# A change to a kernel

A Trainium2 kernel in raw Bass. Each change is traced through the code before it is run; then its result is given, and at the end why.

## The inputs

From the reference program:

~~~python
kernel_name = 'mk_prb_d1_jaxref_r4_b363d1'
_drawn_inputs = setup_inputs
def setup_inputs(seed: int=0):
    np.random.seed(seed)
    _w = jnp.asarray
    def _L0_attn_setup():
        import jax, jax.numpy as jnp
        import numpy as np
        BSZ, L, D, N = (2, 512, 256, 16)
        key = jax.random.key(seed)
        ks = jax.random.split(key, 6)
        x = jax.random.normal(ks[0], (BSZ, L, D), dtype=jnp.float32)
        A = -0.5 - 0.5 * jax.random.uniform(ks[1], (D, N), dtype=jnp.float32)
        s = 1.0 / np.sqrt(D)
        W_delta = jax.random.normal(ks[2], (D, D), dtype=jnp.float32) * s
        delta_bias = jnp.zeros((D,), dtype=jnp.float32)
        W_B = jax.random.normal(ks[3], (D * N, D), dtype=jnp.float32) * s
        W_C = jax.random.normal(ks[4], (D * N, D), dtype=jnp.float32) * s
        return {'x': x, 'A': A, 'W_delta': W_delta, 'delta_bias': delta_bias, 'W_B': W_B, 'W_C': W_C}
    _L0_attn_in = _L0_attn_setup()
    def _L0_ffn_setup():
        import jax, jax.numpy as jnp
        import numpy as np
        E = 8
        K = 2
        D = 256
        P = 1024
        key = jax.random.key(seed)
        ks = jax.random.split(key, 8)
        s = lambda fan_in: 1.0 / np.sqrt(fan_in)
        x = jax.random.normal(ks[0], (2, 512, D), dtype=jnp.float32)
        W1 = jax.random.normal(ks[1], (E, D, P), dtype=jnp.float32) * s(D)
        b1 = jax.random.normal(ks[2], (E, P), dtype=jnp.float32) * 0.01
        W2 = jax.random.normal(ks[3], (E, P, D), dtype=jnp.float32) * s(P)
        b2 = jax.random.normal(ks[4], (E, D), dtype=jnp.float32) * 0.01
        Wr = jax.random.normal(ks[5], (D, E), dtype=jnp.float32) * s(D)
        br = jax.random.normal(ks[6], (E,), dtype=jnp.float32) * 0.01
        return {'x': x, 'W1': W1, 'b1': b1, 'W2': W2, 'b2': b2, 'Wr': Wr, 'br': br}
    _L0_ffn_in = _L0_ffn_setup()
    _d = {'L0_attn_x': _L0_attn_in['x'], 'L0_attn_A': _L0_attn_in['A'], 'L0_attn_W_delta': _L0_attn_in['W_delta'], 'L0_attn_delta_bias': _L0_attn_in['delta_bias'], 'L0_attn_W_B': _L0_attn_in['W_B'], 'L0_attn_W_C': _L0_attn_in['W_C'], 'L0_ffn_W1': _L0_ffn_in['W1'], 'L0_ffn_b1': _L0_ffn_in['b1'], 'L0_ffn_W2': _L0_ffn_in['W2'], 'L0_ffn_b2': _L0_ffn_in['b2'], 'L0_ffn_Wr': _L0_ffn_in['Wr'], 'L0_ffn_br': _L0_ffn_in['br']}
    _x0 = _d['L0_attn_x']
    _d['L0_attn_x'] = jax.random.normal(jax.random.fold_in(jax.random.key(seed), 1), (2, 2048, 256), dtype=_x0.dtype)
    del _x0
    return _d
def setup_inputs(seed=0):
    import zlib
    import numpy as np
    out = dict(_drawn_inputs(seed))
    spreads = {'L0_attn_delta_bias': (0.0, 0.1)}
    factors = {'L0_ffn_b1': 38.052, 'L0_ffn_b2': 25.632, 'L0_ffn_br': 5.714}
    for name, (base, spread) in spreads.items():
        noise = np.random.default_rng([zlib.crc32(name.encode()), seed]).standard_normal(out[name].shape)
        drawn = base * np.exp(spread * noise) if base else spread * noise
        out[name] = jnp.asarray(drawn.astype(out[name].dtype))
    for name, factor in factors.items():
        out[name] = (out[name] * factor).astype(out[name].dtype)
    return out
~~~

## The kernel

This version passes the check below. Parts that the changes do not touch are left out, as marked.

~~~python
from contextlib import ExitStack
import concourse.bass as bass
import concourse.mybir as mybir
from concourse.alu_op_type import AluOpType as ALU
F32 = mybir.dt.float32
F16 = mybir.dt.float16
I32 = mybir.dt.int32
U32 = mybir.dt.uint32
ACT = mybir.ActivationFunctionType
AX = mybir.AxisListType
P = 128
B, L, D = 2, 2048, 256
T = B * L
N = 16
E = 8
F = 1024
KC = D // P
FC = F // P
NT = T // P
CH = 512
CT = CH // P
NCH = T // CH
RCH = L // CH
EPS = 1e-5
WSCALE = 64.0
BT = 256
BS = BT // P
NBLK = 2 * T // BT + E - 1
NSLOT = NBLK * BT
MAXB = T // BT
BIG = 3.0e38
TILES = KC * N
PIECE = 1024
NPIECE = 4
META = 4
class Chain:
    def __init__(self, eng, sem):
        self.eng, self.sem, self.n = eng, sem, 0
# ... lines 39 to 42 left out
def project_z(nc, keep, out, c, done):
    for hf in range(KC):
        k = 0
        for kc in range(KC):
            for a, b in ((0, 0), (0, 1), (1, 0)):
                k += 1
                ins = nc.tensor.matmul(out[hf][:], keep["Wd"][:, a, kc, hf * P:(hf + 1) * P],
                                       keep["xT"][:, bass.ds(c, 1), b, kc, :].squeeze(1),
                                       start=(k == 1), stop=(k == 3 * KC))
    ins.then_inc(done, 1)
def softplus_parts(nc, act, keep, src, z_ready, z_count, chain, chain_at, taken, ln_done):
    act.wait_ge(z_ready, z_count)
    for hf in range(KC):
        bias = keep["dbias"][:, hf:hf + 1]
        nc.scalar.activation(keep["zt"][:, hf], src[hf][:], ACT.Abs, scale=1.0 / WSCALE, bias=bias).then_inc(chain, 1)
        ins = nc.scalar.activation(keep["rel"][:, hf], src[hf][:], ACT.Relu, scale=1.0 / WSCALE, bias=bias)
# ... lines 59 to 63 left out
    nc.scalar.activation(keep["zt"][:], keep["zt"][:], ACT.Ln, bias=1.0).then_inc(ln_done, 1)
def prologue(nc, io, keep, banks, ctx):
    def sb(name, shape, dt):
        return ctx.enter_context(nc.sbuf_tensor(name, shape, dt))
    def sem(name):
        return ctx.enter_context(nc.semaphore(name))
    GN = 2
    GW = GN * D
    NG = N // GN
# ... lines 73 to 75 left out
    xcur = sb("xcur", [P, 2, CT, D], F32)
    stWd = sb("stWd", [P, KC, D], F32)
# ... lines 78 to 85 left out
    var = sb("var", [P, NT], F32)
    ident, ident16 = keep["ident"], keep["ident16"]
    ones = sb("ones", [P, P], F16)
    tri = sb("tri", [P, P], F16)
    rev = sb("rev", [P, E], F32)
# ... lines 91 to 97 stand in the diff
    b_in = [sem("b_in0"), sem("b_in1")]
    c_in = [sem("c_in0"), sem("c_in1")]
    XP = 4
    x_in = [sem(f"x_in{k}") for k in range(XP)]
    consts = sem("consts")
    zero_set = sem("zero_set")
# ... lines 104 to 128 left out
    wb_v = io["WBT"].rearrange("(c p) m -> p c m", p=P)
    wc_v = io["WCT"].rearrange("(c p) m -> p c m", p=P)
# ... lines 131 to 141 left out
    before = sb("before", [P, E], F32)
# ... lines 143 to 146 left out
    cmpe = sb("cmpe", [P, NBLK, E], F32)
    slotf = sb("slotf", [P, 2, NT], F32)
    ebf = sb("ebf", [P, NBLK], F32)
    def xt_at(part, kc, i, par, lo=0, n=CH):
        return xT[:, bass.ds(i * 2 + par, 1), part, kc, lo:lo + n].squeeze(1)
    def row_at(part, i, par):
        return rows[:, bass.ds(i * (2 * CT) + par * CT, CT), part, :]
    def turned_parts(par, kc):
        return banks[par * KC + kc][:].bitcast(F16).rearrange("p (b t) -> p b t", b=2)
    block = ctx.enter_context(nc.Block())
    @block.sync
    def _(sp):
        for k in range(XP):
            tiles = slice(k * NT // XP, (k + 1) * NT // XP)
            sp.dma_start(xall[:, tiles, 0:D], io["x_tok"][:, tiles, :]).then_inc(x_in[k], 16)
        sp.dma_start(stWd[:], io["WdT"].rearrange("(c p) m -> p c m", p=P)).then_inc(small_in, 16)
        sp.dma_start(stWr[:], io["Wr"].rearrange("(c p) m -> p c m", p=P)).then_inc(small_in, 16)
        sp.dma_start(brb[:], io["br"].partition_broadcast(P)).then_inc(small_in, 16)
        sp.dma_start(keep["A"][:], io["A"].rearrange("(h p) n -> p h n", p=P)).then_inc(small_in, 16)
        sp.dma_start(keep["dbias"][:], io["dbias"]).then_inc(small_in, 16)
        with sp.Fori(0, NG // 2) as i:
            for par in range(2):
                at = i * (2 * GW) + par * GW
                sp.wait_ge(b_lo, i * 2 + (par + 1))
# ... lines 171 to 180 stand in the diff
        pool.sem_inc(row_lo, 2)
        nc.gpsimd.memset(zero[:], 0.0).then_inc(zero_set, 1)
        nc.gpsimd.memset(ident[:], 0.0)
        nc.gpsimd.memset(tri[:], 1.0)
        nc.gpsimd.memset(ones[:], 1.0)
# ... lines 186 to 195 left out
        nc.gpsimd.iota(blk[:], pattern=[[1, NBLK]], base=0, channel_multiplier=0,
                       allow_small_or_imprecise_dtypes=True)
        nc.gpsimd.iota(xall[:, :, D], pattern=[[P, NT]], base=1, channel_multiplier=1,
# ... lines 199 to 206 left out
        def c_low(i):
            for par in range(2):
                pool.wait_ge(c_hi, i * 2 + (par + 1))
                at = i * (2 * GW) + par * GW
                nc.gpsimd.tensor_tensor(WC[:, 1, :, bass.ds(at, GW)], stC[:, par], WC[:, 0, :, bass.ds(at, GW)],
# ... lines 212 to 218 left out
        nc.gpsimd.tensor_tensor(dcur[:], rel[:], zt[:], ALU.add).then_inc(delta_ready, 1)
        pool.wait_ge(delta_ready, 1)
    @block.scalar
    def _(act):
        act.wait_ge(small_in, 80)
        nc.scalar.activation(stWd[:], stWd[:], ACT.Copy, scale=WSCALE).then_inc(act_chain, 1)
        nc.scalar.activation(stWr[:], stWr[:], ACT.Copy, scale=WSCALE).then_inc(act_chain, 1)
# ... lines 226 to 231 stand in the diff
            at = i * (2 * GW) + par * GW
            act.wait_ge(b_in[par], i * 16 + 16)
            nc.scalar.activation(WB[:, 0, :, bass.ds(at, GW)], stB[:, par], ACT.Copy, scale=WSCALE).then_inc(b_hi, 1)
            act.wait_ge(c_in[par], i * 16 + 16)
            nc.scalar.activation(stC[:, par], stC[:, par], ACT.Copy, scale=WSCALE).then_inc(c_scaled, 1)
            act.wait_ge(c_scaled, i * 2 + (par + 1))
            nc.scalar.activation(WC[:, 0, :, bass.ds(at, GW)], stC[:, par], ACT.Copy).then_inc(c_hi, 1)
        def high_rows(i):
            for par in range(2):
                act.wait_ge(xn_ready, i * 2 + (par + 1))
                nc.scalar.activation(row_at(0, i, par), xcur[:, par], ACT.Copy).then_inc(row_hi, 1)
        def weights_and_copy(i, ahead):
# ... lines 244 to 247 left out
            act.wait_ge(xt_ready, i * (2 * KC) + 1)
            nc.scalar.activation(xt_at(slice(0, 2), 0, i, 0), turned_parts(0, 0), ACT.Copy).then_inc(xt_done[0][0], 1)
        act.sem_inc(xt_done[0][0], 1)
        high_rows(0)
        with act.Fori(0, NCH // 2 - 1) as i:
# ... lines 253 to 258 stand in the diff
    def _(dve):
        v = nc.vector
        dve.sem_inc(b_lo, 2)
        for par, kc in ((0, 1), (1, 0), (1, 1)):
            dve.sem_inc(xt_done[par][kc], 1)
        for k in range(XP):
            dve.wait_ge(x_in[k], 16)
            with dve.Fori(k * NT // XP // 4, (k + 1) * NT // XP // 4) as i:
                for q in range(4):
                    one = bass.ds(i * 4 + q, 1)
                    v.bn_stats(stats[:, one, :].rearrange("p a b -> p (a b)"),
                               xall[:, one, 0:D].rearrange("p a b -> p (a b)")).then_inc(stat_chain, 1)
# ... lines 271 to 274 left out
        ch.run(v.tensor_tensor(mean[:], m_e, m_o, ALU.add))
        ch.run(v.tensor_scalar(mean[:], mean[:], 0.5, None, ALU.mult))
        ch.run(v.tensor_tensor(std[:], m_e, m_o, ALU.subtract))
        ch.run(v.scalar_tensor_tensor(std[:], std[:], 0.25, std[:], ALU.mult, ALU.mult))
        ch.run(v.tensor_tensor(var[:], q_e, q_o, ALU.add))
        ch.run(v.scalar_tensor_tensor(var[:], var[:], 1.0 / D, std[:], ALU.mult, ALU.add))
        ch.run(v.tensor_scalar(var[:], var[:], EPS, None, ALU.add))
# ... lines 282 to 284 left out
        ch.run(v.tensor_tensor(std[:], rstd[:], rstd[:], ALU.mult))
        ch.run(v.tensor_tensor(std[:], std[:], var[:], ALU.mult))
        ch.run(v.tensor_scalar(std[:], std[:], -0.5, 1.5, ALU.mult, ALU.add))
        ch.run(v.tensor_tensor(rstd[:], rstd[:], std[:], ALU.mult))
# ... lines 289 to 292 left out
        def normalise(i):
            for par in range(2):
                dve.wait_ge(row_lo, i * 2 + (par + 1))
                for q in range(CT):
                    t = i * (2 * CT) + (par * CT + q)
                    ins = v.tensor_scalar(xcur[:, par, q, :], xall[:, bass.ds(t, 1), 0:D].rearrange("p a b -> p (a b)"),
                                          mean[:, bass.ds(t, 1)], rstd[:, bass.ds(t, 1)],
                                          ALU.subtract, ALU.mult)
                ins.then_inc(xn_ready, 1)
        def weights_and_copy(i, ahead):
            for par in range(2):
                at = i * (2 * GW) + par * GW
                dve.wait_ge(b_hi, i * 2 + (par + 1))
                v.scalar_tensor_tensor(WB[:, 1, :, bass.ds(at, GW)], stB[:, par], WSCALE, WB[:, 0, :, bass.ds(at, GW)],
                                       ALU.mult, ALU.subtract).then_inc(b_lo, 1)
            if ahead:
                normalise(i + 1)
            for par, kc in ((0, 1), (1, 0), (1, 1)):
                dve.wait_ge(xt_ready, i * (2 * KC) + (par * KC + kc + 1))
                v.tensor_scalar(xt_at(slice(0, 2), kc, i, par), turned_parts(par, kc), 1.0, None,
                                ALU.mult).then_inc(xt_done[par][kc], 1)
# ... lines 314 to 319 left out
        def per_token(ap):
            return ap.unsqueeze(2).broadcast_to([P, NT, E])
        def per_expert(ap):
            return ap.unsqueeze(1).broadcast_to([P, NT, E])
        sc_ps = banks[6][:, 0:NT * E].rearrange("p (i e) -> p i e", e=E)
        ch.run(v.scalar_tensor_tensor(sc[:], sc_ps, 1.0 / WSCALE, per_expert(brb[:]), ALU.mult, ALU.add))
        for k, oh in ((0, oh1), (1, oh2)):
            ch.run(v.tensor_reduce(mx[:, k, :], sc[:], AX.X, ALU.max))
            ch.run(v.tensor_tensor(tmp[:], sc[:], per_token(mx[:, k, :]), ALU.is_equal))
            ch.run(v.tensor_tensor(tmp[:], tmp[:], per_expert(rev[:]), ALU.mult))
            ch.run(v.tensor_reduce(top[:], tmp[:], AX.X, ALU.max))
            ch.run(v.tensor_tensor(oh[:], per_expert(rev[:]), per_token(top[:]), ALU.is_equal))
            if k == 0:
                ch.run(v.scalar_tensor_tensor(sc[:], oh[:], -BIG, sc[:], ALU.mult, ALU.add))
        ch.run(v.tensor_tensor(keep["w"][:, 0, :], mx[:, 1, :], mx[:, 0, :], ALU.subtract))
        dve.sem_inc(gap_ready, 1)
        ch.run(v.tensor_tensor(M[:].rearrange("p e i -> p i e"), oh1[:], oh2[:], ALU.add))
        ch.run(v.tensor_tensor_scan(cs[:].rearrange("p e i -> p (e i)"), one_r[:], M[:].rearrange("p e i -> p (e i)"),
                                    0.0, ALU.mult, ALU.add))
        last = cs[:, :, NT - 1]
        ch.run(v.memset(before[:, 0:1], 0.0))
        ch.run(v.tensor_copy(before[:, 1:E], cs[:, 0:E - 1, NT - 1]))
        ch.run(v.tensor_tensor(rowc[:], last, before[:], ALU.subtract))
# ... lines 343 to 345 left out
        earlier, total = banks[7][:, 0:E], banks[7][:, E:2 * E]
        ch.run(v.tensor_tensor(cmpb[:], total.unsqueeze(2).broadcast_to([P, E, MAXB]),
                               thr[:].unsqueeze(1).broadcast_to([P, E, MAXB]), ALU.is_gt))
        ch.run(v.tensor_reduce(nblk[:], cmpb[:], AX.X, ALU.add))
        ch.run(v.tensor_scalar(nblk[:], nblk[:], 1.0, None, ALU.max))
        ch.run(v.tensor_tensor_scan(endb[:], one_r[:, 0:E], nblk[:], 0.0, ALU.mult, ALU.add))
        ch.run(v.tensor_tensor(off[:], endb[:], nblk[:], ALU.subtract))
        ch.run(v.scalar_tensor_tensor(off[:], off[:], float(BT), earlier, ALU.mult, ALU.add))
        ch.run(v.tensor_tensor(off[:], off[:], before[:], ALU.subtract))
        ch.run(v.tensor_tensor(cs[:], cs[:], off[:].unsqueeze(2).broadcast_to([P, E, NT]), ALU.add))
        for k, oh in ((0, oh1), (1, oh2)):
            ch.run(v.tensor_tensor(tmp[:], oh[:], cs[:].rearrange("p e i -> p i e"), ALU.mult))
            ch.run(v.tensor_reduce(slotf[:, k, :], tmp[:], AX.X, ALU.add))
        ch.run(v.tensor_copy(keep["slot"][:], slotf[:]))
        ch.run(v.tensor_copy(xall[:, :, D + 1], slotf[:, 0, :]))
        ch.run(v.tensor_tensor(cmpe[:], endb[:].unsqueeze(1).broadcast_to([P, NBLK, E]),
                               blk[:].unsqueeze(2).broadcast_to([P, NBLK, E]), ALU.is_le))
        ch.run(v.tensor_reduce(ebf[:], cmpe[:], AX.X, ALU.add))
        ch.run(v.tensor_scalar(keep["eblk"][:], ebf[:], float(E - 1), None, ALU.min))
        dve.wait_ge(gap_exp, 1)
        ch.run(v.tensor_scalar(top[:], keep["w"][:, 1, :], 1.0, None, ALU.add))
        ch.run(v.reciprocal(keep["w"][:, 0, :], top[:]))
        ch.run(v.tensor_tensor(keep["w"][:, 1, :], keep["w"][:, 1, :], keep["w"][:, 0, :], ALU.mult))
        ch.run(v.tensor_copy(xall[:, :, D + 2], keep["w"][:, 0, :]))
        ch.run(v.tensor_tensor(xall[:, :, D + 3], keep["w"][:, 1, :], keep["w"][:, 0, :], ALU.subtract))
    @block.tensor
    def _(pe):
# ... lines 373 to 375 left out
        with pe.Fori(0, NCH // 2) as i:
            for par in range(2):
# ... lines 378 to 380 left out
                for kc in range(KC):
                    for b in range(2):
                        for q in range(CT):
                            t = bass.ds(i * (2 * CT) + (par * CT + q), 1)
# ... lines 385 to 387 left out
            for par in range(2):
                for done in xt_done[par]:
                    pe.wait_ge(done, i + 2)
                for q in range(CT):
                    n = 0
                    for kc in range(KC):
                        for a, b in ((0, 0), (0, 1), (1, 0), (1, 1)):
                            n += 1
                            ins = mm(banks[6][:, bass.ds(i * (2 * CT * E) + (par * CT + q) * E, E)],
# ... lines 397 to 399 left out
        project_z(nc, keep, banks[4:6], 0, z_ready)
        pe.wait_ge(cnt_ready, 1)
        mm(banks[7][:, 0:E], tri[:], rowc[:], start=True, stop=True)
        mm(banks[7][:, E:2 * E], ones[:], rowc[:], start=True, stop=True).then_inc(cnt_sum, 1)
TILE_N = NCH * TILES
SPLITS = E * NPIECE
E0 = 36
EARLY, LONG, STEP = E, 6, 5
# ... lines 408 to 414 stand in the diff
HIDDEN_AT = {block_start(b) + q: (b, q) for b in range(NBLK) for q in range(2)}
DOWN_AT = {block_start(b + 1) + 2 + k + (b + 1 < EARLY): (b, k) for b in range(NBLK) for k in range(3)}
TURN_AT = {block_start(b) - 2: b for b in range(NBLK)}
# ... lines 418 to 423 stand in the diff
    return g
Z_AT = {quiet(c * TILES + 13 + 15 * hf): (c + 1, hf) for c in range(NCH - 1) for hf in range(KC)}
ROW_AT = {quiet(c * TILES + 21 + 16 * hf): (c, hf) for c in range(NCH) for hf in range(KC) if (c, hf) < (NCH - 1, 1)}
def turn_bank_uses():
    order = []
    for g in range(TILE_N):
        if g in ROW_AT:
            order.append(("row",) + ROW_AT[g])
# ... lines 432 to 435 left out
    return {name: i for i, name in enumerate(order)}
def tile_banks(always, spare):
    last, bank, before = {}, [], []
    for g in range(TILE_N):
        allowed = always + ([spare] if g < E0 - 2 or g >= E_END else [])
        pick = min(allowed, key=lambda k: last.get(k, -1))
        bank.append(pick)
        before.append(last.get(pick))
        last[pick] = g
    return bank, before
def split_order():
    order = [(0, 0), (0, 1), (1, 0), (1, 1)]
# ... lines 448 to 452 left out
PIECES = split_order()
PIECE_AT = {k: E0 - 18 + 4 * k if k < 4 else block_start((k - 4) // 4) + 3 + k % 4 for k in range(SPLITS)}
def pieces_before(expert, last_part):
    n = PIECES.index((expert, last_part)) + 1
    return [(n + HL_BUF - 1 - r) // HL_BUF for r in range(HL_BUF)]
def row_add_step(c):
    return (c + 1) * TILES + (20 if c == 0 else 14)
def adds_before():
    count, n = {}, 0
    for g in range(TILE_N + 8):
        for c in range(NCH - 1):
            if row_add_step(c) == g:
                count["row", c] = n
                n += 1
        if g - 3 in TAKE_Y_AT:
            count["block", TAKE_Y_AT[g - 3]] = n
            n += BS
    return count, n
def expert_of(eng, keep, b):
    return eng.value_load(keep["eblk"][0:1, b:b + 1], min_val=0, max_val=E - 1)
def scan_and_experts(nc, io, keep, banks, ctx):
    def sb(name, shape, dt):
        return ctx.enter_context(nc.sbuf_tensor(name, shape, dt))
    def sem(name):
        return ctx.enter_context(nc.semaphore(name))
    AR, MR, HR = 5, 4, 3
    LEAD = AR - 1
    aexp = sb("aexp", [P, AR, CH], F32)
    ax = sb("ax", [P, MR, CH], F32)
    hb = sb("hb", [P, HR, CH], F32)
    x32 = sb("x32", [P, CH], F32)
# ... lines 484 to 486 left out
    state = sb("state", [P, TILES], F32)
    base = sb("base", [P, CT, D], F32)
    wst = sb("wst", [P, W_BUF, PIECE], F32)
    whl = sb("whl", [P, HL_BUF, 2, PIECE], F16)
    xb32 = sb("xb", [P, 2, BS, D + META], F32)
# ... lines 492 to 498 stand in the diff
    trash = sb("trash", [P, BS], F32)
# ... lines 500 to 506 stand in the diff
    xT, WB, WC, A = keep["xT"], keep["WB"], keep["WC"], keep["A"]
    dcur, xrows = keep["dcur"], keep["x"]
    xflat = xrows[:].rearrange("p t d -> p (t d)")
    w1 = xflat[:, 0:2048].bitcast(F16).rearrange("p (c h f) -> p c h f", c=KC, h=2)
    w2 = xflat[:, 2048:4096].bitcast(F16).rearrange("p (c h f d) -> p c h f d", c=2, h=2, f=FC // 2)
    h32 = xflat[:, 4096:6144].rearrange("p (f s) -> p f s", f=FC)
    hs0 = xflat[:, 6144:8192].bitcast(F16).rearrange("p (a f s) -> p a f s", a=2, f=FC)
    hs = [[hs0[:, a] for a in range(2)],
          [xT[:, 0].rearrange("p a c t -> p (a c t)").rearrange("p (f s) -> p f s", f=FC), hs1_low[:]]]
    a_ready = sem("a_ready")
    em1_done = sem("em1_done")
# ... lines 518 to 523 stand in the diff
    c_taken = sem("c_taken")
    state_saved = sem("state_saved")
    x32_done = sem("x32_done")
    z_chain = sem("z_chain")
    ln_done = sem("ln_done")
    delta_done = sem("delta_done")
    piece_in = [sem(f"piece_in{k}") for k in range(W_BUF)]
    piece_out = [sem(f"piece_out{k}") for k in range(HL_BUF)]
# ... lines 532 to 534 left out
    scattered = sem("scattered")
    turn_made = sem("turn_made")
    turn_taken = sem("turn_taken")
    y_made = sem("y_made")
    y_taken = sem("y_taken")
# ... lines 540 to 545 stand in the diff
    hi_done = sem("hi_done")
    lo_done = sem("lo_done")
    consts_set = sem("consts_set")
    second_set = sem("second_set")
    w_moved = sem("w_moved")
    w_set = sem("w_set")
    empty_set = sem("empty_set")
    target_set = sem("target_set")
    row_found = sem("row_found")
    acc_set = sem("acc_set")
    added = sem("added")
# ... lines 557 to 559 left out
    ADD, ADDS = adds_before()
    acc_rows = io["acc"][1:T + 1, :]
    acc_tok = acc_rows.rearrange("(i p) d -> p i d", p=P)
    xs_v = io["xs"].rearrange("(b s p) d -> p b s d", s=BS, p=P)
    LAST_ROWS = slice((NCH - 1) * CT, NCH * CT)
    def tile(g):
        return g // TILES, g % TILES // N, g % N
    def products(g):
        return g + 1 - (g // N + 1)
    def chunk_tokens(c):
        return slice(c * CT, (c + 1) * CT)
    block = ctx.enter_context(nc.Block())
    @block.sync
    def _(sp):
        def load_piece(k):
            (ex, pc), r = PIECES[k], k % W_BUF
            if k >= W_BUF:
                sp.wait_ge(p_lo, k - W_BUF + 1)
            if pc < KC:
                sp.dma_start(wst[:, r, :], io["W1"][ex, pc * P:(pc + 1) * P, :]).then_inc(piece_in[r], 16)
            else:
                fc = (pc - KC) * (FC // 2)
                sp.dma_start(wst[:, r, :].rearrange("p (c d) -> p c d", d=D),
                             io["W2"][ex, fc * P:(fc + FC // 2) * P, :].rearrange("(c p) d -> p c d", p=P))\
                    .then_inc(piece_in[r], 16)
        def store_piece(k):
            ex, pc = PIECES[k]
            sp.wait_ge(p_lo, k + 1)
            sp.dma_start(io["wsplit"][ex, :, pc, :, :].rearrange("p h f -> p (h f)"),
                         whl[:, k % HL_BUF].rearrange("p h f -> p (h f)")).then_inc(piece_out[k % HL_BUF], 16)
        def split_stored(expert, last_part):
            for r, n in enumerate(pieces_before(expert, last_part)):
                sp.wait_ge(piece_out[r], n * 16)
        def load_w1(b):
            ex = expert_of(sp, keep, b)
# ... lines 595 to 600 left out
            sp.dma_start(w1, io["wsplit"][bass.ds(ex, 1), :, 0:KC].rearrange("a p c h f -> p (a c) h f"))\
                .then_inc(w1_in, 16)
            sp.dma_start(b1[:, b % 2], io["b1"][bass.ds(ex, 1)].rearrange("a p c -> p (a c)")).then_inc(w1_in, 16)
        def load_w2(b):
# ... lines 605 to 618 stand in the diff
                sp.wait_ge(w_set, b - 1)
                sp.wait_ge(target_set, b - 1)
            sp.dma_start(xb32[:, b % 2], xs_v[:, b]).then_inc(xb_in[b % 2], 16)
        for k in range(W_BUF):
            load_piece(k)
        for g in range(TILE_N):
            for k in range(SPLITS):
                if PIECE_AT[k] + 2 == g:
                    store_piece(k)
                    if k + W_BUF < SPLITS:
                        load_piece(k + W_BUF)
            if g == E0 - 4:
# ... lines 631 to 634 left out
            if g == E0 + 2:
                sp.dma_start(acc_rows, io["x"].rearrange("b l d -> (b l) d")).then_inc(acc_set, 16)
            b, q = HIDDEN_AT.get(g - 1, (NBLK, 0))
            if q == 1 and b + 1 < NBLK:
                load_w1(b + 1)
            b, k = DOWN_AT.get(g - 1, (NBLK, 0))
            if k == 2 and b + 1 < NBLK:
# ... lines 642 to 647 stand in the diff
        sp.wait_ge(added, ADDS * 16)
        sp.dma_start(base[:], acc_tok[:, LAST_ROWS, :]).then_inc(base_in, 16)
        for c in range(NCH - 1):
            if c != NCH // 2 - 1 and c != NCH - 2:
                continue
            lo, hi = (0, (c + 1) * CH) if c < NCH // 2 else (NCH // 2 * CH, (c + 1) * CH)
            sp.dma_start(io["out"].rearrange("b l d -> (b l) d")[lo:hi, :],
                         acc_rows[lo:hi, :]).then_inc(out_done, 16)
        sp.wait_ge(turn_taken, len(USE) + 1)
        sp.dma_start(io["out_tok"][:, LAST_ROWS, :], base[:]).then_inc(out_done, 16)
        sp.wait_ge(out_done, 3 * 16)
    @block.scalar
    def _(act):
        def exp_tile(g):
            c, hf, n = tile(g)
            if n == 0 and c >= 1:
                act.wait_ge(delta_done, (c - 1) * KC + hf + 1)
            if g >= AR:
                act.wait_ge(h_done, g - AR + 1)
# ... lines 667 to 676 stand in the diff
            nc.scalar.activation(state[:, s:s + 1], hb[:, g % HR, CH - 1:CH], ACT.Copy).then_inc(state_saved, 1)
        def scale_piece(k):
            r = k % W_BUF
            act.wait_ge(piece_in[r], (k // W_BUF + 1) * 16)
            nc.scalar.activation(wst[:, r, :], wst[:, r, :], ACT.Copy, scale=WSCALE).then_inc(p_scaled, 1)
        def high_piece(k):
            if k >= HL_BUF:
                act.wait_ge(piece_out[k % HL_BUF], k // HL_BUF * 16)
            act.wait_ge(p_scaled, k + 1)
            nc.scalar.activation(whl[:, k % HL_BUF, 0, :], wst[:, k % W_BUF, :], ACT.Copy).then_inc(p_hi, 1)
        def take_z(c, hf):
# ... lines 688 to 691 left out
            bias = keep["dbias"][:, hf:hf + 1]
            nc.scalar.activation(zt[:], Tps[:], ACT.Abs, scale=1.0 / WSCALE, bias=bias).then_inc(z_chain, 1)
            nc.scalar.activation(rel[:], Tps[:], ACT.Relu, scale=1.0 / WSCALE, bias=bias).then_inc(turn_taken, 1)
# ... lines 695 to 697 left out
            nc.scalar.activation(zt[:], zt[:], ACT.Ln, bias=1.0).then_inc(ln_done, 1)
        def gelus(b, q):
# ... lines 700 to 702 left out
            for fc in range(q * (FC // 2), (q + 1) * (FC // 2)):
                if fc % 2 == 0:
                    act.wait_ge(H_done, b * PAIRS + fc // 2 + 1)
                nc.scalar.activation(h32[:, fc, :], Hps[fc // 2 % 2][:, fc % 2 * BT:(fc % 2 + 1) * BT],
                                     ACT.Gelu_apprx_tanh, bias=b1[:, b % 2, fc:fc + 1],
                                     scale=1.0 / WSCALE).then_inc(gelu_done, 1)
        def high_h(b, q):
# ... lines 710 to 713 left out
            nc.scalar.activation(hs[b % 2][0][:, fs, :], h32[:, fs, :], ACT.Copy).then_inc(hi_done, 1)
        for g in range(LEAD):
            exp_tile(g)
        for g in range(MR - 1):
            less_one(g)
        for g in range(TILE_N):
            b, q = HIDDEN_AT.get(g - 1, (None, None))
            if b is not None:
                gelus(b, q)
                high_h(b, q)
                if q == 1 and g - 1 + LEAD < TILE_N:
# ... lines 725 to 728 left out
            if g >= 1 and (g - 1) // TILES % RCH != RCH - 1:
# ... lines 730 to 732 left out
            if q != 0 and g + LEAD < TILE_N:
                exp_tile(g + LEAD)
            if g + MR - 1 < TILE_N:
                less_one(g + MR - 1)
            for k in range(SPLITS):
                if PIECE_AT[k] == g:
                    high_piece(k)
# ... lines 740 to 754 stand in the diff
            nc.gpsimd.tensor_tensor(dcur[:, hf], rel[:], zt[:], ALU.add).then_inc(delta_done, 1)
        def low_piece(k):
            pool.wait_ge(p_hi, k + 1)
            nc.gpsimd.tensor_tensor(whl[:, k % HL_BUF, 1, :], wst[:, k % W_BUF, :], whl[:, k % HL_BUF, 0, :],
                                    ALU.subtract).then_inc(p_lo, 1)
        def scatter(j):
            i, k = j // 2, j % 2
            nc.gpsimd.indirect_dma_start(
                out=io["xs"], out_offset=bass.IndirectOffsetOnAxis(keep["slot"][:, k, i:i + 1], 0),
# ... lines 764 to 769 left out
        def slot_data(b):
            token, _, w0, dw = (xb32[:, b % 2, :, D + m] for m in range(META))
            tt = nc.gpsimd.tensor_tensor
            pool.wait_ge(second_set, b + 1)
            tt(second[:], second[:], dw, ALU.mult).then_inc(w_moved, 1)
            pool.wait_ge(empty_set, b + 1)
            tt(empty[:], empty[:], token, ALU.add).then_inc(row_found, 1)
# ... lines 777 to 785 stand in the diff
            nc.gpsimd.tensor_tensor(yo[:], yo[:], wslot[:].unsqueeze(2).broadcast_to([P, BS, D]),
                                    ALU.mult).then_inc(y_weighted, 1)
            pool.wait_ge(y_weighted, b + 1)
            pool.wait_ge(target_set, b + 1)
# ... lines 790 to 796 stand in the diff
            if c == 0:
                pool.wait_ge(acc_set, 16)
            else:
                pool.wait_ge(added, ADD["row", c] * 16)
            nc.gpsimd.dma_start(acc_tok[:, chunk_tokens(c), :], base[:], accum_op=ALU.add).then_inc(added, 16)
        nc.gpsimd.iota(own[:], pattern=[[P, BS]], base=0, channel_multiplier=1,
                       allow_small_or_imprecise_dtypes=True)
        nc.gpsimd.iota(trash[:], pattern=[[P, BS]], base=T + 1, channel_multiplier=1,
                       allow_small_or_imprecise_dtypes=True).then_inc(consts_set, 1)
        for g in range(TILE_N):
            c, s = divmod(g, TILES)
            if s % N == 0:
                restore_x(c, s // N)
# ... lines 810 to 814 left out
            if g == 0:
                pool.wait_ge(keep["zeros_out"], 16)
# ... lines 817 to 822 left out
            b, q = HIDDEN_AT.get(g - 4, (None, None))
# ... lines 824 to 828 left out
            if g - 3 in TAKE_Y_AT:
                add_block(TAKE_Y_AT[g - 3])
            if g - 3 in SLOT_DATA_AT:
                slot_data(SLOT_DATA_AT[g - 3])
    @block.vector
    def _(dve):
# ... lines 835 to 843 stand in the diff
            first = c % RCH == 0
            saved = (c // RCH * (RCH - 1) + c % RCH - 1) * TILES + s + 1
            if g >= HR:
                cp = (g - HR) // TILES
                if cp % RCH != RCH - 1:
                    dve.wait_ge(state_saved, (cp // RCH * (RCH - 1) + cp % RCH) * TILES + (g - HR) % TILES + 1)
            if not first:
                dve.wait_ge(state_saved, saved)
            v.tensor_tensor_scan(hb[:, g % HR], aexp[:, g % AR], banks[b_bank[g]][:],
                                 0.0 if first else state[:, s:s + 1], ALU.mult, ALU.add).then_inc(h_done, 1)
        def hc_op(g):
            c, hf, n = tile(g)
            bank = banks[c_bank[g]][:]
            dve.wait_ge(C_ready, g + 1)
            dve.wait_ge(h_done, g + 1)
            if n == 0 and c >= 1:
                dve.wait_ge(turn_made, USE["row", c - 1, hf] + 1)
            dst, done = (ysum[:, hf], c_taken) if n == 0 else (bank, hc_done)
            v.scalar_tensor_tensor(dst, hb[:, g % HR], keep["rA"][:, hf, n:n + 1], bank, ALU.mult,
                                   ALU.mult).then_inc(done, 1)
        def acc_op(g):
# ... lines 865 to 869 left out
            v.tensor_tensor(ysum[:, hf], ysum[:, hf], banks[c_bank[g]][:], ALU.add).then_inc(c_taken, 1)
        def slot_marks(b):
            token, slot0 = xb32[:, b % 2, :, D], xb32[:, b % 2, :, D + 1]
# ... lines 873 to 875 left out
            else:
                dve.wait_ge(w_set, b)
                dve.wait_ge(target_set, b)
            v.scalar_tensor_tensor(second[:], slot0, -float(b * BT), own[:], ALU.add,
                                   ALU.not_equal).then_inc(second_set, 1)
            v.scalar_tensor_tensor(empty[:], token, 0.0, trash[:], ALU.is_equal, ALU.mult).then_inc(empty_set, 1)
        def take_x(b):
            dve.wait_ge(turn_made, USE["turn", b] + 1)
            if b >= 1:
                dve.wait_ge(H_done, b * PAIRS)
# ... lines 886 to 895 stand in the diff
            if hf == 0 and c >= 1:
                dve.wait_ge(added, (ADD["row", c - 1] + 1) * 16)
            v.tensor_scalar(base[:, :, hf * P:(hf + 1) * P], Tps[:].rearrange("p (q d) -> p q d", q=CT),
                            1.0 / (WSCALE * WSCALE), None, ALU.mult).then_inc(turn_taken, 1)
        def last_rows(hf, bank):
            dst = base[:, :, hf * P:(hf + 1) * P]
            v.scalar_tensor_tensor(dst, bank[:].rearrange("p (q d) -> p q d", q=CT), 1.0 / (WSCALE * WSCALE), dst,
                                   ALU.mult, ALU.add).then_inc(turn_taken, 1)
        ux_op(0)
        for g in range(TILE_N):
# ... lines 906 to 908 left out
                slot_marks(SLOT_AT[g])
            if g in TAKE_Y_AT:
                take_y(TAKE_Y_AT[g])
            if g - 1 in ROW_AT and ROW_AT[g - 1][0] < NCH - 1:
                take_rows(*ROW_AT[g - 1])
# ... lines 914 to 919 stand in the diff
        acc_op(TILE_N - 1)
        dve.wait_ge(base_in, 16)
        dve.wait_ge(turn_made, USE["row", NCH - 1, 0] + 1)
        last_rows(0, Tps)
        dve.wait_ge(y_made, NBLK + 1)
        last_rows(1, Yps)
    @block.tensor
    def _(pe):
        mm = nc.tensor.matmul
        def project(bank, W, g, done):
            c, hf, n = tile(g)
            k = 0
            for kc in range(KC):
                for a, b in ((0, 0), (0, 1), (1, 0)):
                    k += 1
                    ins = mm(bank[:], W[:, a, kc, n, hf * P:(hf + 1) * P], xT[:, c, b, kc, :],
                             start=(k == 1), stop=(k == 3 * KC))
            ins.then_inc(done, 1)
        def project_b(g):
            if b_before[g] is not None:
                pe.wait_ge(h_done, b_before[g] + 1)
            if g >= E_END and b_bank[g] == 4:
                pe.wait_ge(gelu_done, NBLK * FC)
            project(banks[b_bank[g]], WB, g, B_ready)
        def project_c(g):
            if c_before[g] is not None:
                pe.wait_ge(c_taken, c_before[g] + 1)
            if g >= E_END and c_bank[g] == 5:
                pe.wait_ge(gelu_done, NBLK * FC)
            project(banks[c_bank[g]], WC, g, C_ready)
# ... lines 950 to 952 left out
        def turn(b):
            pe.wait_ge(xb_in[b % 2], (b // 2 + 1) * 16)
            turn_free(("turn", b))
            for a in range(2):
                for kc in range(KC):
                    for s in range(BS):
                        at = (a * KC + kc) * BS + s
# ... lines 960 to 963 left out
        def hidden(b, q):
            if q == 0:
                pe.wait_ge(turn_taken, USE["turn", b] + 1)
                pe.wait_ge(w1_in, (b + 1) * 32)
                if b == 0:
                    pe.wait_ge(h_done, max(g for g in range(E0) if b_bank[g] == 4) + 1)
                    pe.wait_ge(c_taken, max(g for g in range(E0) if c_bank[g] == 5) + 1)
            for fc in range(q * (FC // 2), (q + 1) * (FC // 2)):
# ... lines 972 to 975 left out
                    for a, c in ((0, 0), (0, 1), (1, 0)):
                        k += 1
                        ins = mm(Hps[fc // 2 % 2][:, fc % 2 * BT:(fc % 2 + 1) * BT], w1[:, kc, a, fc * P:(fc + 1) * P],
                                 xbt[:, c, kc, :], start=(k == 1), stop=(k == 3 * KC))
                if fc % 2 == 1:
# ... lines 981 to 987 stand in the diff
            for s, fc in DOWN[DOWN_CUT[part]:DOWN_CUT[part + 1]]:
                for k, (a, c) in enumerate(((0, 0), (0, 1), (1, 0))):
                    ins = mm(Yps[:, s * D:(s + 1) * D], hs[b % 2][a][:, fc, s * P:(s + 1) * P],
                             w2[:, fc // (FC // 2), c, fc % (FC // 2), :], start=(fc == 0 and k == 0),
# ... lines 992 to 1003 left out
        def turn_rows(c, hf, bank, done):
            pe.wait_ge(c_taken, c * TILES + (hf + 1) * N)
            for q in range(CT):
                ins = nc.tensor.transpose(bank[:, q * P:(q + 1) * P], ysum[:, hf, q * P:(q + 1) * P], keep["ident"][:])
            ins.then_inc(done, 1)
        project_b(0)
        for g in range(TILE_N):
            if g + 1 < TILE_N:
# ... lines 1012 to 1017 left out
            if g in ROW_AT:
                turn_free(("row",) + ROW_AT[g])
# ... lines 1020 to 1024 left out
        pe.wait_ge(y_taken, NBLK)
        turn_rows(NCH - 1, 1, Yps, y_made)
def program(nc, io):
    io["xs"] = nc.dram_tensor("xs", [NSLOT, D + META], F32).ap()
    io["acc"] = nc.dram_tensor("acc", [T + 1 + BT, D], F32).ap()
    io["wsplit"] = nc.dram_tensor("wsplit", [E, P, NPIECE, 2, PIECE], F16).ap()
    io["x_tok"] = io["x"].rearrange("b (i p) d -> p (b i) d", p=P)
    io["out_tok"] = io["out"].rearrange("b (i p) d -> p (b i) d", p=P)
    with ExitStack() as ctx:
        keep = {}
        def kp(name, shape, dt):
            keep[name] = ctx.enter_context(nc.sbuf_tensor(f"k_{name}", shape, dt))
        kp("WB", [P, 2, KC, N, D], F16)
        kp("WC", [P, 2, KC, N, D], F16)
        kp("xT", [P, NCH, 2, KC, CH], F16)
        kp("Wd", [P, 2, KC, D], F16)
        kp("dcur", [P, KC, CH], F32)
        kp("A", [P, KC, N], F32)
        kp("rA", [P, KC, N], F32)
# ... lines 1044 to 1050 stand in the diff
        kp("x", [P, NT, D + META], F32)
        keep["rows"] = keep["x"][:].bitcast(F16)[:, :, 0:2 * D].rearrange("p t (a d) -> p t a d", a=2)
        keep["zeros_out"] = ctx.enter_context(nc.semaphore("zeros_out"))
        banks = [ctx.enter_context(nc.psum_tensor(f"bank{i}", [P, 512], F32)) for i in range(8)]
        with ExitStack() as c1:
            prologue(nc, io, keep, banks, c1)
        with ExitStack() as c1:
            scan_and_experts(nc, io, keep, banks, c1)
def kernel(**inputs):
# ... lines 1060 to 1063 left out
    arrays = {
# ... lines 1065 to 1068 left out
        "WBT": a["L0_attn_W_B"].reshape(D, N, D).transpose(2, 1, 0).reshape(D, N * D),
        "WCT": a["L0_attn_W_C"].reshape(D, N, D).transpose(2, 1, 0).reshape(D, N * D),
# ... lines 1071 to 1073 left out
        "b2": a["L0_ffn_b2"],
# ... lines 1075 to 1079 left out
    io = {k: nc.dram_tensor(f"in_{k}", v.shape, mybir.dt.from_np(v.dtype), kind="ExternalInput").ap()
          for k, v in arrays.items()}
    io["out"] = nc.dram_tensor("out", (B, L, D), F32, kind="ExternalOutput").ap()
    program(nc, io)
    r = run_bass_kernel_spmd(nc, [{f"in_{k}": v for k, v in arrays.items()}], core_ids=[0])
    return r.results[0]["out"]
~~~

## The check

Each version is built for the chip and then run in the instruction-level simulator with its race detector on. The run must end, and the outputs must be finite and agree with the reference within bounds. A version can fail by a data race, a semaphore race, a deadlock, NaN or inf, wrong values, a read of memory that it has not written, or a refusal by the build. The simulator fills memory that was never written with NaN and refuses most reads of bytes that still belong to an earlier tile.

## Change 1, to the kernel above

~~~diff
--- before.py
+++ after.py
@@ -91,7 +91,7 @@
     thr = sb("thr", [P, MAXB], F32)
     blk = sb("blk", [P, NBLK], F32)
     one_r = sb("one_r", [P, NT * E], F32)
-    zero = keep["zero"]
+    zero = sb("zero", [P, D + META], F32)
     rel, zt, dcur = sb("rel0", [P, KC, CH], F32), sb("zt0", [P, KC, CH], F32), keep["dcur"]
     start = {"rel": rel, "zt": zt, "dbias": keep["dbias"]}
     small_in = sem("small_in")
@@ -171,10 +171,6 @@
                 sp.dma_start(stB[:, par], wb_v[:, :, bass.ds(at, GW)]).then_inc(b_in[par], 16)
                 sp.wait_ge(c_lo, i * 2 + (par + 1))
                 sp.dma_start(stC[:, par], wc_v[:, :, bass.ds(at, GW)]).then_inc(c_in[par], 16)
-        sp.wait_ge(zero_set, 1)
-        sp.dma_start(io["xs"].rearrange("(p r) d -> p r d", p=P),
-                     zero[:].unsqueeze(1).broadcast_to([P, NSLOT // P, D + META])).then_inc(
-                         keep["zeros_out"], 16)
     @block.gpsimd
     def _(pool):
         pool.sem_inc(c_lo, 2)
@@ -226,6 +222,9 @@
         act.wait_ge(act_chain, 2)
         nc.scalar.activation(Wd[:, 0], stWd[:], ACT.Copy).then_inc(wd_hi, 1)
         nc.scalar.activation(Wr[:, 0], stWr[:], ACT.Copy).then_inc(wd_hi, 1)
+        act.wait_ge(zero_set, 1)
+        act.dma_start(io["xs"].rearrange("(p r) d -> p r d", p=P),
+                      zero[:].unsqueeze(1).broadcast_to([P, NSLOT // P, D + META])).then_inc(keep["zeros_out"], 16)
         act.wait_ge(var_ready, 1)
         nc.scalar.activation(std[:], var[:], ACT.Sqrt).then_inc(std_ready, 1)
         def weight_group(i, par):
@@ -253,6 +252,7 @@
             weights_and_copy(i, True)
         weights_and_copy(NCH // 2 - 1, False)
         softplus_parts(nc, act, start, banks[4:6], z_ready, 1, z_chain, 0, None, ln_ready)
+        act.wait_ge(keep["zeros_out"], 16)
         act.wait_ge(gap_ready, 1)
         nc.scalar.activation(keep["w"][:, 1, :], keep["w"][:, 0, :], ACT.Exp).then_inc(gap_exp, 1)
     @block.vector
@@ -408,7 +408,7 @@
 PAIRS = FC // 2
 DOWN = [(s, fc) for s in range(BS) for fc in range(FC)]
 DOWN_CUT = (0, 6, 11, 16)
-W_BUF = HL_BUF = 2
+W_BUF, HL_BUF = 3, 2
 def block_start(b):
     return E0 + LONG * min(b, EARLY) + STEP * max(b - EARLY, 0)
 E_END = block_start(NBLK)
@@ -418,6 +418,9 @@
 TAKE_Y_AT = {block_start(b + 1) + 5 + (b + 1 < EARLY): b for b in range(NBLK)}
 SLOT_AT = {block_start(b) + 4: b for b in range(NBLK)}
 SLOT_DATA_AT = {block_start(b) + 5 + (b < EARLY): b for b in range(NBLK)}
+DIRECT = set(range(1, E0, 2))
+SPLIT_TILES = [g for g in range(TILE_N) if g not in DIRECT]
+RANK = {g: i for i, g in enumerate(SPLIT_TILES)}
 def quiet(g):
     while any(k in TURN_AT for k in (g - 1, g, g + 1)):
         g += 1
@@ -492,7 +495,7 @@
     xb = xb32[:].bitcast(F16)
     xbt = sb("xbt", [P, 2, KC, BT], F16)
     b1 = sb("b1", [P, 2, FC], F32)
-    b2 = sb("b2", [P, 2, D], F32)
+    b2 = sb("b2", [P, D], F32)
     yo = sb("yo", [P, BS, D], F32)
     hs1_low = sb("hs1_low", [P, FC, BT], F16)
     own = sb("own", [P, BS], F32)
@@ -500,7 +503,7 @@
     second = sb("second", [P, BS], F32)
     wslot = sb("wslot", [P, BS], F32)
     empty = sb("empty", [P, BS], F32)
-    target = sb("target", [P, BS], U32)
+    target = sb("target", [P, 2, BS], U32)
     Hps, Yps, Tps = banks[4:6], banks[6], banks[7]
     b_bank, b_before = tile_banks([0, 1], 4)
     c_bank, c_before = tile_banks([2, 3], 5)
@@ -518,6 +521,7 @@
     ax_done = sem("ax_done")
     B_ready = sem("B_ready")
     C_ready = sem("C_ready")
+    ub_done = sem("ub_done")
     ux_done = sem("ux_done")
     h_done = sem("h_done")
     hc_done = sem("hc_done")
@@ -540,6 +544,7 @@
     y_weighted = sem("y_weighted")
     w1_in = sem("w1_in")
     w2_in = sem("w2_in")
+    b2_in = sem("b2_in")
     xb_in = [sem("xb_in0"), sem("xb_in1")]
     H_done = sem("H_done")
     gelu_done = sem("gelu_done")
@@ -605,14 +610,16 @@
             ex = expert_of(sp, keep, b)
             if b >= 1:
                 sp.wait_ge(y_made, b)
-            if b >= 2:
-                sp.wait_ge(y_taken, b - 1)
             if b < E:
                 split_stored(b, NPIECE - 1)
             sp.dma_start(w2.rearrange("p c h f d -> p c h (f d)"),
                          io["wsplit"][bass.ds(ex, 1), :, KC:NPIECE].rearrange("a p c h f -> p (a c) h f"))\
                 .then_inc(w2_in, 16)
-            sp.dma_start(b2[:, b % 2], io["b2"][bass.ds(ex, 1), :].broadcast_to([P, D])).then_inc(w2_in, 16)
+        def load_b2(b):
+            ex = expert_of(sp, keep, b)
+            if b >= 1:
+                sp.wait_ge(y_taken, b)
+            sp.dma_start(b2[:], io["b2"][bass.ds(ex, 1), :].broadcast_to([P, D])).then_inc(b2_in, 16)
         def load_slots(b):
             if b >= 2:
                 sp.wait_ge(turn_made, USE["turn", b - 2] + 1)
@@ -642,6 +649,10 @@
                 load_w2(b + 1)
             if g == block_start(1) + 1:
                 load_w2(0)
+                load_b2(0)
+            b = TAKE_Y_AT.get(g - 2, NBLK)
+            if b + 1 < NBLK:
+                load_b2(b + 1)
             b = SLOT_DATA_AT.get(g - 2, NBLK)
             if b + 2 < NBLK:
                 load_slots(b + 2)
@@ -667,10 +678,13 @@
             nc.scalar.activation(aexp[:, g % AR], dcur[:, hf, :], ACT.Exp,
                                  scale=A[:, hf, n:n + 1]).then_inc(a_ready, 1)
         def less_one(g):
+            if g in DIRECT:
+                return
             act.wait_ge(a_ready, g + 1)
-            if g >= MR:
-                act.wait_ge(ux_done, g - MR + 1)
-            nc.scalar.activation(ax[:, g % MR], aexp[:, g % AR], ACT.Copy, bias=-1.0).then_inc(em1_done, 1)
+            k = RANK[g]
+            if k >= MR:
+                act.wait_ge(ux_done, SPLIT_TILES[k - MR] + 1)
+            nc.scalar.activation(ax[:, k % MR], aexp[:, g % AR], ACT.Copy, bias=-1.0).then_inc(em1_done, 1)
         def save_state(g):
             act.wait_ge(h_done, g + 1)
             s = g % TILES
@@ -740,15 +754,22 @@
     @block.gpsimd
     def _(pool):
         def restore_x(c, hf):
-            if c or hf:
-                pool.wait_ge(ax_done, c * TILES + hf * N)
+            first = c * TILES + hf * N
+            if first:
+                pool.wait_ge(ax_done, sum(1 for g in range(first) if g not in DIRECT))
+                last = max(g for g in DIRECT if g < first)
+                if last >= first - N:
+                    pool.wait_ge(ux_done, last + 1)
             nc.gpsimd.tensor_tensor(x32[:], xT[:, c, 0, hf], xT[:, c, 1, hf], ALU.add).then_inc(x32_done, 1)
         def times_x(g):
+            if g in DIRECT:
+                return
             c, hf, n = tile(g)
-            pool.wait_ge(em1_done, g + 1)
+            k = RANK[g]
+            pool.wait_ge(em1_done, k + 1)
             if n == 0:
                 pool.wait_ge(x32_done, c * KC + hf + 1)
-            nc.gpsimd.tensor_tensor(ax[:, g % MR], ax[:, g % MR], x32[:], ALU.mult).then_inc(ax_done, 1)
+            nc.gpsimd.tensor_tensor(ax[:, k % MR], ax[:, k % MR], x32[:], ALU.mult).then_inc(ax_done, 1)
         def add_delta(c, hf):
             pool.wait_ge(a_ready, (c - 1) * TILES + hf * N + N)
             pool.wait_ge(ln_done, (c - 1) * KC + hf + 1)
@@ -777,9 +798,9 @@
             pool.wait_ge(w_moved, b + 1)
             tt(wslot[:], second[:], w0, ALU.add).then_inc(w_set, 1)
             pool.wait_ge(row_found, b + 1)
-            if b >= 1:
-                pool.wait_ge(added, (ADD["block", b - 1] + BS) * 16)
-            nc.gpsimd.tensor_copy(target[:], empty[:]).then_inc(target_set, 1)
+            if b >= 2:
+                pool.wait_ge(added, (ADD["block", b - 2] + BS) * 16)
+            nc.gpsimd.tensor_copy(target[:, b % 2], empty[:]).then_inc(target_set, 1)
         def add_block(b):
             pool.wait_ge(y_taken, b + 1)
             pool.wait_ge(w_set, b + 1)
@@ -790,7 +811,7 @@
             pool.wait_ge(added, ADD["block", b] * 16)
             for s in range(BS):
                 nc.gpsimd.indirect_dma_start(
-                    out=io["acc"], out_offset=bass.IndirectOffsetOnAxis(target[:, s:s + 1], 0),
+                    out=io["acc"], out_offset=bass.IndirectOffsetOnAxis(target[:, b % 2, s:s + 1], 0),
                     in_=yo[:, s], in_offset=None, compute_op=ALU.add).then_inc(added, 16)
         def add_rows(c):
             pool.wait_ge(turn_taken, USE["row", c, KC - 1] + 1)
@@ -835,9 +856,22 @@
         v = nc.vector
         def ux_op(g):
             bank = banks[b_bank[g]][:]
-            dve.wait_ge(ax_done, g + 1)
+            if g in DIRECT:
+                dve.wait_ge(a_ready, g + 1)
+                dve.wait_ge(B_ready, g + 1)
+                v.scalar_tensor_tensor(bank, aexp[:, g % AR], -1.0, bank, ALU.add, ALU.mult).then_inc(ub_done, 1)
+                return
+            dve.wait_ge(ax_done, RANK[g] + 1)
             dve.wait_ge(B_ready, g + 1)
-            v.tensor_tensor(bank, ax[:, g % MR], bank, ALU.mult).then_inc(ux_done, 1)
+            v.tensor_tensor(bank, ax[:, RANK[g] % MR], bank, ALU.mult).then_inc(ux_done, 1)
+        def direct_op(g):
+            if g not in DIRECT:
+                return
+            c, hf, n = tile(g)
+            bank = banks[b_bank[g]][:]
+            dve.wait_ge(ub_done, sum(1 for k in DIRECT if k <= g))
+            dve.wait_ge(x32_done, c * KC + hf + 1)
+            v.tensor_tensor(bank, bank, x32[:], ALU.mult).then_inc(ux_done, 1)
         def scan_op(g):
             c, s = divmod(g, TILES)
             dve.wait_ge(ux_done, g + 1)
@@ -886,10 +920,11 @@
             v.tensor_copy(xbt[:].rearrange("p a c s -> p (a c s)"), Tps[:].bitcast(F16)).then_inc(turn_taken, 1)
         def take_y(b):
             dve.wait_ge(y_made, b + 1)
+            dve.wait_ge(b2_in, (b + 1) * 16)
             if b >= 1:
                 dve.wait_ge(added, (ADD["block", b - 1] + BS) * 16)
             v.scalar_tensor_tensor(yo[:], Yps[:].rearrange("p (s d) -> p s d", d=D), 1.0 / WSCALE,
-                                   b2[:, b % 2].unsqueeze(1).broadcast_to([P, BS, D]), ALU.mult,
+                                   b2[:].unsqueeze(1).broadcast_to([P, BS, D]), ALU.mult,
                                    ALU.add).then_inc(y_taken, 1)
         def take_rows(c, hf):
             dve.wait_ge(turn_made, USE["row", c, hf] + 1)
@@ -914,6 +949,7 @@
             if g + 1 < TILE_N:
                 ux_op(g + 1)
             scan_op(g)
+            direct_op(g + 1)
             if g >= 1:
                 acc_op(g - 1)
             hc_op(g)
@@ -981,7 +1017,7 @@
                     ins.then_inc(H_done, 1)
         def down(b, part):
             if part == 0:
-                pe.wait_ge(w2_in, (b + 1) * 32)
+                pe.wait_ge(w2_in, (b + 1) * 16)
                 pe.wait_ge(lo_done, b * 2 + 2)
                 if b >= 1:
                     pe.wait_ge(y_taken, b)
@@ -1044,7 +1080,6 @@
         kp("dbias", [P, KC], F32)
         kp("ident", [P, P], F32)
         kp("ident16", [P, P], F16)
-        kp("zero", [P, D + META], F32)
         kp("w", [P, 2, NT], F32)
         kp("slot", [P, 2, NT], U32)
         kp("eblk", [P, NBLK], I32)
~~~

### Trace

1. The hunks, in order.
 - Prologue: `zero` moves from `keep` to a prologue-local SBUF tensor. The DMA zeroing `io["xs"]` moves from sync to scalar, with `zero_set` before it and a `zeros_out` wait near the block's end.
 - `W_BUF` goes 2→3 (`wst`, `piece_in`); `HL_BUF` stays 2. New `DIRECT`, `SPLIT_TILES`, `RANK`.
 - `b2` becomes single, `target` double. New semaphores `ub_done`, `b2_in`.
 - `load_w2` loses its b2 part and a `y_taken` wait; `load_b2` is new.
 - `less_one`, `restore_x`, `times_x`, `ux_op` count split tiles; `direct_op` is new (banks 0, 1, 4, `x32`).
 - `slot_data`, `add_block`, `take_y`, `down` and `kp("zero")` follow.

2. Zeroing. Is `zero` written before the DMA? `memset(zero[:]).then_inc(zero_set, 1)` comes early on Pool, and `act.wait_ge(zero_set, 1)` precedes the DMA. The tensor now dies with the prologue. `act.wait_ge(keep["zeros_out"], 16)` makes scalar stay until the full 16, which per the Trainium skill's DMA page means that all data landed. The scan's own `pool.wait_ge(keep["zeros_out"], 16)` remains. The removed sync wait only guarded the moved DMA. Pool does not need scalar to reach that memset, so there is no cycle.

3. Space in the scan phase, bytes per partition.
 - Kept: WB 32768, WC 32768, xT 32768, Wd 2048, dcur 4096, A+rA 256, dbias 8, ident 512, ident16 256, w 256, slot 256, eblk 156 (NBLK = 39), x 33280. Total 139428.
 - Scan: aexp 10240, ax 8192, hb 6144, x32 2048, state 128, base 4096, wst 12288, whl 8192, xb 4160, xbt 2048, b1 64, b2 1024, yo 2048, hs1_low 4096, small ones 56. Total 64824.
 - `zt`, `rel`, `ysum` are declared in left-out lines; their uses imply 2048+2048+4096 = 8192.
 - Sum 212444, against about 212,800. It leaves about 400. Rounding the small tensors up to 32 bytes adds under 200. It fits narrowly, on that reading of the hidden shapes. The prologue sum is unchanged by the move.

4. Pieces with three slots. Loads 0, 1, 2 start at once. At step `PIECE_AT[k] + 2`, `store_piece(k)` is followed by `load_piece(k+3)`, which waits `p_lo` ≥ k+1. `p_lo` of k follows `p_hi`, which follows `p_scaled`, so slot k%3 is fully read. Piece 3 waits `piece_in[0]` ≥ 32; piece 23 waits `piece_in[2]` ≥ 128, the eighth load of that slot. `whl` still uses `HL_BUF`, as do `pieces_before` and the `piece_out` wait.

5. `w2` and `b2`. Did the removed `y_taken` wait guard `w2`? `w2` is read only by `down`, and `sp.wait_ge(y_made, b)` covers that. `w2_in` now gains 16 per block, and `down` waits `(b + 1) * 16`. For `b2`, load b waits `y_taken` ≥ b, the only reader of load b−1, and `take_y(b)` waits `b2_in` ≥ (b+1)*16. Load 38 follows take 37, so one buffer suffices.

6. Could sync stall in `load_b2`? With b=0: block_start(1)=42, `take_y(0)` is at DVE step 48, `load_b2(1)` at sync step 50. Stores for pieces 8..11 belong to steps 50..53 if block_start(1)+3.. = 45..48 is plus 2, hence 47..50. Correction: pieces 8..11 have steps 45..48 and stores at 47..50, and the store loop comes first in step 50. The next high piece (step 51) needs the store of step 49. `take_y(0)` needs `y_made` 1, already waited for by `load_w2(1)` at step 48, and `b2_in` 16 from step 43. `take_y(1)` additionally needs `added` of block 0, issued by Pool at step 51, before DVE step 54. In the late spacing, take b at block_start(b+1)+5 needs slots loaded a block earlier. No cycle appears.

7. `target`. Block b writes half b%2 after `added` reaches the end of block b−2. At Pool's `slot_data(b)`, `add_block(b-1)` was issued first in the same step, and it waited `added` ≥ ADD["block", b-1]*16, which already includes b−2. The half being read in flight is (b−1)%2, the other one. `empty` is still guarded by `target_set`; `wslot` by `y_weighted` inside `add_block`.

8. Rank counting for `ax`. Split tiles are 0, 2, …, 34, 36, 37, …. Tile 8 has k=4, waits `ux_done` ≥ 1, slot 0 of tile 0. Tile 36 has k=18 and waits for tile 28 (29); tile 40 has k=22 and waits `ux_done` ≥ 37. Is `ux_done` in tile order? DVE at step g issues either the split multiply of g+1 or `direct_op(g+1)`, once each, before step g+1. So count g+1 means tile g. `ax_done` waits use `RANK[g] + 1`, matching `em1_done` `k + 1`. The awaited tile is never later than g−4, so no new cycle arises.

9. Direct tiles. Tile 1: waits `a_ready` 2 and `B_ready` 2, writes the bank, `ub_done` 1; then `scan_op(0)` on another bank; then `direct_op(1)` waits `ub_done` 1 and `x32_done` 1. Tile 35 waits `ub_done` 18, with 18 members. The same-engine read after write has its semaphore wait, one of the cures that the Trainium skill's VectorE page names. Each instruction has one PSUM input (`bank`) and one SBUF input; output is fp32. `(a−1)·B·x` equals the old product up to rounding.
 `aexp` slot reuse waits `h_done`, after `ux_done`. PE refills the bank after `h_done`, which `scan_op` raises after `ux_done`.

10. `x32` now has a second reader. Restore at 16: `ax_done` 8, last direct 15, `ux_done` 16. At 32: 16 and 32. At 48: `ax_done` 30, last 35 ≥ 32, `ux_done` 36. At 64: 35 < 48, only `ax_done` 46. Can Pool block DVE? `direct_op(15)` runs in DVE step 14 and needs from Pool only `x32_done` 1 and the split tiles up to 14, already made by Pool. For 32, DVE step 30 likewise; the exp of tile 31 is issued at scalar step 27. `exp_tile(32)` waits for a delta, but DVE does not need tile 32 to reach `direct_op(31)`. It closes.

11. Left out: the body of `high_h`'s waits and the Pool steps calling `times_x`. They stand unchanged, and nothing printed shows them using the old tile count of `ax_done` or `em1_done`.

12. No fault was found. The riskiest new access is the DVE read of single-buffered `x32`, closed by `pool.wait_ge(ux_done, last + 1)`; the next risk is the space margin of about 400 bytes. The forecast is that the version passes.

Verdict before the run: it passes the check (chance of passing: 87 in 100).

### Result

The version failed with a data race.

~~~text
RaceCondition: Single-core race (core 0)
READ(acc) without proper synchronization with prior op WRITE(acc) that updates added to 16, but this READ only waited on added >= 0. Both are SDMA packets (numbered per (queue, engine) ring, over the whole run, in the order their producers registered them): prior is packet #64 on SWDGE queue 0 (qPoolDynamic) engine 0; current is packets on SWDGE queue 0 (qPoolDynamic) engines 0,1,2,3,4,5,6,7,8,9,10,11,12,13,14,15 (#66 on engine 0): same ring (engine 0), but no packet from #64 up to (not including) #66 carries DMB, and a bit on the later packet itself orders nothing before it. Remedy: DMB on th [cut]
Prior Instruction I-7012 :  PL DMACopy out=[dt.float32@acc_set:[[256, 4353], [1, 256]]] in=[dt.float32@yo_set:[[512, 128], [1, 256]], dt.uint32@target_set:[[4, 128], [1, 1]], R[Pool_last_index_7010]] queue=qPoolDynamic mode=Copy oob_is_err=True cce_op=AluOpType.add single_packet=False ant_dge_precooked=False  update:S[added]+=16
Current Instruction I-7030 :  PL DMACopy wait:S[acc_set]>=16 out=[dt.float32@acc_set+256:[[256, 128], [32768, 4], [1, 256]]] in=[dt.float32@base_set:[[1024, 128], [256, 4], [1, 256]]] queue=qPoolDynamic mode=Copy oob_is_err=True cce_op=AluOpType.add single_packet=False ant_dge_precooked=False  update:S[added]+=16
~~~

## Trying a fix

The message pairs I-7012, the first scatter-add of block 0, which raises `added` to 16, with I-7030, the `base` add of `add_rows(0)`, which waited for `acc_set` 16 but for `added` only 0; its remedy is cut off. `adds_before()` puts block 0 at step 48+3 = 51 and row 0 at step 52, so `ADD["row", 0]` is 2. Before the change, `slot_data(1)`, called after `add_block(0)` in step 51, waited for `added` 32 and hid the gap. The line `if b >= 2:` with `b - 2` removed that wait. The double `target` is sound, so the wait belongs in `add_rows`: chunk 0 needs `ADD["row", 0] * 16` = 32 besides `acc_set`. Restoring the wait in `slot_data` would undo that part. The other printed adds, `add_block` and later rows, already wait for their own counts.

~~~diff
--- before.py
+++ after.py
@@ -818,6 +818,5 @@
             if c == 0:
                 pool.wait_ge(acc_set, 16)
-            else:
-                pool.wait_ge(added, ADD["row", c] * 16)
+            pool.wait_ge(added, ADD["row", c] * 16)
             nc.gpsimd.dma_start(acc_tok[:, chunk_tokens(c), :], base[:], accum_op=ALU.add).then_inc(added, 16)
         nc.gpsimd.iota(own[:], pattern=[[P, BS]], base=0, channel_multiplier=1,
~~~

Both DMAs of block 0 are issued by Pool before `add_rows(0)`, so the wait for 32 can be met and orders both scatter-adds before the row add. It also places the row's increment after those that `take_y(1)` and `slot_data(2)` count. No new cycle or space appears. The remaining risk is a second fault later in the run, in the direct tiles, the single `b2` or a left-out wait; the recounts show none. Chance of passing: 88 in 100.

The patched version passed the check.

The run confirms that the wait for 32 removes the reported race and that no second fault shows in the simulator; the patched version was not run on a chip. The patch cures the fault. It keeps `target` double and `acc_set` for chunk 0. It gives up the unsafe overlap of the row add with the scatters of block 0, and it also holds the Pool work that follows `add_rows(0)` until `added` reaches 32. The call of `add_rows` stands in left-out lines. Its place after `slot_data(1)` is taken from `row_add_step` and `adds_before()`, and the packet order in the message agrees that it follows the scatter-add. No printed line shows another place to mend.

## Why change 1 failed

The DMA page of the Trainium skill gives the deciding rule: on one ring a later DMA's read is not ordered after an earlier DMA's write, so sharing the ring is no substitute for a wait on the completion count. Before the change the row add borrowed that wait from `slot_data(1)`.

A chip could be harmed: both DMAs accumulate into `acc`, and an update landing between another accumulate's read and write is lost. That is not run.

The trace in hindsight. Step 7 left a gap: what it says of `target` holds, but it examined the removed `b >= 1` wait only as protection of `target`, and never listed what else that wait held back in Pool's program order. At b = 1 there is no block b−2, and `add_block(0)` waits only for `added` ≥ 0, so nothing on Pool then waited for the scatters of block 0 before the row add.

Step 6 had already placed block 0's add in Pool's order. Evaluating `row_add_step(0)` and reading `if c == 0:` beside it would have shown a row add that follows by one step and relied on the removed wait.

Step 12 was wrong: it found no fault, forecast a pass and ranked `x32` and space as the main risks. The byte sums and rank counts of steps 3 and 8 recount correctly.

To carry over. When double buffering lets a DMA completion wait be relaxed, list the later instructions of the waiting engine, DMAs among them, which the wait also held back. For accumulates that may touch the same bytes, compare each one's own wait with the computed issue order, especially special cases such as `c == 0`.
